# Clean-up of the step-chain helper, the q/k store loop, the attention stage's set-up fills and the expert/combine call layout

A Trainium2 kernel in raw Bass, reviewed for correctness before it was run.

## The reference

~~~python
import numpy as np
import jax
import jax.numpy as jnp
def _softmax(x, axis=-1):
    return jax.nn.softmax(x, axis=axis)
def _gelu(x):
    return jax.nn.gelu(x, approximate=True)
def _silu(x):
    return jax.nn.silu(x)
def _sigmoid(x):
    return jax.nn.sigmoid(x)
def _layernorm(x, axis=-1, eps=1e-5):
    m = jnp.mean(x, axis=axis, keepdims=True)
    v = jnp.var(x, axis=axis, keepdims=True)
    return (x - m) / jnp.sqrt(v + eps)
def _scatter_add(tgt, idx, src, axis=0):
    return tgt.at[idx].add(src)
def _segment_sum(src, seg, n):
    return jax.ops.segment_sum(src, seg, n)
kernel_name = 'mk_adj_ffn_d1_adj_256_5d840a'
def setup_inputs(seed: int = 0):
    np.random.seed(seed)
    _w = jnp.asarray
    def _rec_inputs():
        import jax
        import jax.numpy as jnp
        _gk = jax.random.key(seed)
        x = -0.000929 + 1 * jax.random.normal(jax.random.fold_in(_gk, 1), (4096, 256), jnp.float32)
        _w = (1.0 + jnp.arange(4096, dtype=jnp.float32)) ** -0.5
        _w = _w / _w.mean()
        _pij = jnp.clip(0.00390625 * _w[:, None] * _w[None, :], 0.0, 1.0)
        _a = jax.random.uniform(jax.random.fold_in(_gk, 2), (4096, 4096)) < _pij
        adj = _a.astype(jnp.int32)
        return x, adj
    x, adj = _rec_inputs()
    def _L0_gnn_setup():
        import jax, jax.numpy as jnp
        import numpy as np
        N = 4096
        F_IN = 256
        F_OUT = 64
        H = 4
        ALPHA = 0.2
        NEG_BIG = -9000000000000000.0
        key = jax.random.key(seed)
        k1, k2, k3, k4 = jax.random.split(key, 4)
        x = jax.random.normal(k1, (N, F_IN), dtype=jnp.float32)
        adj = jax.random.randint(k2, (N, N), 0, 2, dtype=jnp.int32)
        limW = float(np.sqrt(6.0 / (F_IN + F_OUT)))
        W = jax.random.uniform(k3, (H, F_IN, F_OUT), jnp.float32, -limW, limW)
        lima = float(np.sqrt(6.0 / (2 * F_OUT + 1)))
        a = jax.random.uniform(k4, (H, 2 * F_OUT, 1), jnp.float32, -lima, lima)
        return {'x': x, 'adj': adj, 'W': W, 'a': a}
    _L0_gnn_all = _L0_gnn_setup()
    _L0_gnn_in = {k: v for k, v in _L0_gnn_all.items() if k in ('W', 'a', )}
    del _L0_gnn_all
    def _L0_ffn_setup():
        import jax, jax.numpy as jnp
        import numpy as np
        B, T, C = (64, 384, 256)
        NH, NKV = (4, 2)
        HD = C // NH
        NREP = NH // NKV
        NE, TOPK = (8, 2)
        HID = int(8 / 3 * C)
        EPS_RMS = 1e-06
        def _rope_tables(t_len):
            inv_freq = 1.0 / 10000.0 ** (np.arange(0, HD, 2, dtype=np.float32) / HD)
            t = np.arange(t_len, dtype=np.float32)
            freqs = np.outer(t, inv_freq)
            emb = np.concatenate([freqs, freqs], axis=-1)
            return (jnp.asarray(np.cos(emb)), jnp.asarray(np.sin(emb)))
        def _rotate_half(x):
            h = x.shape[-1] // 2
            return jnp.concatenate([-x[..., h:], x[..., :h]], axis=-1)
        def _rmsnorm(v, w):
            return v * jax.lax.rsqrt(jnp.mean(v * v, axis=-1, keepdims=True) + EPS_RMS) * w
        key = jax.random.key(seed)
        ks = jax.random.split(key, 10)
        s = lambda k, shape: jax.random.normal(k, shape, jnp.float32) * 0.02
        return {'x': jax.random.normal(ks[0], (B, T, C), jnp.float32), 'ln1_w': jnp.ones((C,), jnp.float32), 'ln2_w': jnp.ones((C,), jnp.float32), 'wq': s(ks[1], (NH * HD, C)), 'wk': s(ks[2], (NKV * HD, C)), 'wv': s(ks[3], (NKV * HD, C)), 'wo': s(ks[4], (C, C)), 'router_w': s(ks[5], (NE, C)), 'w1': s(ks[6], (NE, HID, C)), 'w2': s(ks[7], (NE, C, HID)), 'w3': s(ks[8], (NE, HID, C))}
    _L0_ffn_all = _L0_ffn_setup()
    _L0_ffn_in = {k: v for k, v in _L0_ffn_all.items() if k in ('ln1_w', 'ln2_w', 'wq', 'wk', 'wv', 'wo', 'router_w', 'w1', 'w2', 'w3', )}
    del _L0_ffn_all
    return {
        "x": x,
        "adj": adj,
        "L0_gnn_W": _L0_gnn_in["W"],
        "L0_gnn_a": _L0_gnn_in["a"],
        "L0_ffn_ln1_w": _L0_ffn_in["ln1_w"],
        "L0_ffn_ln2_w": _L0_ffn_in["ln2_w"],
        "L0_ffn_wq": _L0_ffn_in["wq"],
        "L0_ffn_wk": _L0_ffn_in["wk"],
        "L0_ffn_wv": _L0_ffn_in["wv"],
        "L0_ffn_wo": _L0_ffn_in["wo"],
        "L0_ffn_router_w": _L0_ffn_in["router_w"],
        "L0_ffn_w1": _L0_ffn_in["w1"],
        "L0_ffn_w2": _L0_ffn_in["w2"],
        "L0_ffn_w3": _L0_ffn_in["w3"],
    }
def reference(x, adj, L0_gnn_W, L0_gnn_a, L0_ffn_ln1_w, L0_ffn_ln2_w, L0_ffn_wq, L0_ffn_wk, L0_ffn_wv, L0_ffn_wo, L0_ffn_router_w, L0_ffn_w1, L0_ffn_w2, L0_ffn_w3):
    import jax
    import jax.numpy as jnp
    def _L0_gnn_ref(x, adj, W, a):
        import jax, jax.numpy as jnp
        import numpy as np
        N = 4096
        F_IN = 256
        F_OUT = 64
        H = 4
        ALPHA = 0.2
        NEG_BIG = -9000000000000000.0
        Wh = jnp.einsum('nf,hfo->hno', x, W)
        a1 = a[:, :F_OUT, 0]
        a2 = a[:, F_OUT:, 0]
        s1 = jnp.einsum('hno,ho->hn', Wh, a1)
        s2 = jnp.einsum('hno,ho->hn', Wh, a2)
        e = jax.nn.leaky_relu(s1[:, :, None] + s2[:, None, :], ALPHA)
        e = jnp.where(adj[None, :, :] > 0, e, NEG_BIG)
        att = jax.nn.softmax(e, axis=-1)
        h_prime = jnp.einsum('hij,hjo->hio', att, Wh)
        return jnp.transpose(h_prime, (1, 0, 2)).reshape(N, H * F_OUT)
    def _L0_ffn_ref(x, ln1_w, ln2_w, wq, wk, wv, wo, router_w, w1, w2, w3):
        import jax, jax.numpy as jnp
        import numpy as np
        B, T, C = (64, 384, 256)
        NH, NKV = (4, 2)
        HD = C // NH
        NREP = NH // NKV
        NE, TOPK = (8, 2)
        HID = int(8 / 3 * C)
        EPS_RMS = 1e-06
        def _rope_tables(t_len):
            inv_freq = 1.0 / 10000.0 ** (np.arange(0, HD, 2, dtype=np.float32) / HD)
            t = np.arange(t_len, dtype=np.float32)
            freqs = np.outer(t, inv_freq)
            emb = np.concatenate([freqs, freqs], axis=-1)
            return (jnp.asarray(np.cos(emb)), jnp.asarray(np.sin(emb)))
        def _rotate_half(x):
            h = x.shape[-1] // 2
            return jnp.concatenate([-x[..., h:], x[..., :h]], axis=-1)
        def _rmsnorm(v, w):
            return v * jax.lax.rsqrt(jnp.mean(v * v, axis=-1, keepdims=True) + EPS_RMS) * w
        Bx, Tx, Cx = x.shape
        h = _rmsnorm(x, ln1_w)
        q = (h @ wq.T).reshape(Bx, Tx, NH, HD).transpose(0, 2, 1, 3)
        k = (h @ wk.T).reshape(Bx, Tx, NKV, HD).transpose(0, 2, 1, 3)
        v = (h @ wv.T).reshape(Bx, Tx, NKV, HD).transpose(0, 2, 1, 3)
        cos, sin = _rope_tables(Tx)
        cos, sin = (cos[None, None], sin[None, None])
        q = q * cos + _rotate_half(q) * sin
        k = k * cos + _rotate_half(k) * sin
        k = jnp.repeat(k, NREP, axis=1)
        v = jnp.repeat(v, NREP, axis=1)
        scores = jnp.einsum('bhtd,bhsd->bhts', q, k) / jnp.sqrt(jnp.float32(HD))
        causal = jnp.tril(jnp.ones((Tx, Tx), dtype=bool))
        scores = jnp.where(causal[None, None], scores, jnp.float32(-1e+30))
        att = jax.nn.softmax(scores, axis=-1)
        y = jnp.einsum('bhts,bhsd->bhtd', att, v).transpose(0, 2, 1, 3).reshape(Bx, Tx, Cx)
        x = x + y @ wo.T
        flat = _rmsnorm(x, ln2_w).reshape(-1, Cx)
        probs = jax.nn.softmax(flat @ router_w.T, axis=-1)
        tp, ti = jax.lax.top_k(probs, TOPK)
        tp = tp / (jnp.sum(tp, axis=-1, keepdims=True) + 1e-09)
        weights = jnp.sum(tp[..., None] * jax.nn.one_hot(ti, NE, dtype=flat.dtype), axis=1)
        out = jnp.zeros_like(flat)
        for e in range(NE):
            hh = jax.nn.silu(flat @ w1[e].T) * (flat @ w3[e].T)
            out = out + weights[:, e:e + 1] * (hh @ w2[e].T)
        return x + out.reshape(Bx, Tx, Cx)
    x = x + _L0_gnn_ref(_layernorm(x, axis=-1), adj, L0_gnn_W, L0_gnn_a)
    x = x + _L0_ffn_ref((_layernorm(x, axis=-1))[None], L0_ffn_ln1_w, L0_ffn_ln2_w, L0_ffn_wq, L0_ffn_wk, L0_ffn_wv, L0_ffn_wo, L0_ffn_router_w, L0_ffn_w1, L0_ffn_w2, L0_ffn_w3)[0]
    return x
_drawn_inputs = setup_inputs
def setup_inputs(seed=0):
    import zlib
    import numpy as np
    out = dict(_drawn_inputs(seed))
    spreads = {'L0_ffn_ln1_w': (1.0, 0.6), 'L0_ffn_ln2_w': (1.0, 0.6)}
    factors = {'L0_ffn_wq': 8.0,
     'L0_ffn_wk': 8.0,
     'L0_ffn_wv': 8.0,
     'L0_ffn_wo': 7.408,
     'L0_ffn_router_w': 6.143,
     'L0_ffn_w1': 5.516,
     'L0_ffn_w2': 5.44,
     'L0_ffn_w3': 5.446}
    for name, (base, spread) in spreads.items():
        noise = np.random.default_rng([zlib.crc32(name.encode()), seed]).standard_normal(out[name].shape)
        drawn = base * np.exp(spread * noise) if base else spread * noise
        out[name] = jnp.asarray(drawn.astype(out[name].dtype))
    for name, factor in factors.items():
        out[name] = (out[name] * factor).astype(out[name].dtype)
    return out
~~~

## The kernel before

This version passed the check below.

Parts that the change does not touch are left out, as marked.

~~~python
from contextlib import ExitStack
import numpy as np
import concourse.bass as bass
from concourse import mybir
P = 128
N = 4096
C = 256
KC = C // P
NT = N // P
CH = 512
NC = N // CH
TPC = CH // P
H = 4
D = C // H
DA = D + 1
PARTS = 3
GW = PARTS * DA
KV = 2
VW = 2 * (D + 1)
QKW = 6 * P
E = 8
HID = 682
MF = HID // P
MR = HID - MF * P
UPW = MF * 2 * P + 64 + MR
MT = MF + 1
PIECES = MT - 1
EW = (KC * UPW + MT * C + PIECES - 1) // PIECES * PIECES
SLOTS = 2 * N // CH + E - 1
RANK = slice(0, E)
EDGES = slice(E, E + NC)
UPTO = slice(E + NC, E + NC + E * E)
SLOT = slice(E + NC + E * E, E + NC + E * E + SLOTS)
ROW = slice(E + NC + E * E + SLOTS, E + NC + E * E + SLOTS + 1)
PLAN_COLS = ROW.stop
SLOPE = 0.2
ALU = mybir.AluOpType
ACT = mybir.ActivationFunctionType
AX = mybir.AxisListType
F32 = mybir.dt.float32
BF16 = mybir.dt.bfloat16
U32 = mybir.dt.uint32
F32R = mybir.dt.float32r
class Pool:
    def __init__(self, nc, ctx):
        self.nc, self.ctx, self.sems = nc, ctx, []
    def sb(self, name, shape, dt=F32):
        return self.ctx.enter_context(self.nc.sbuf_tensor(name, shape, dt))
    def bank(self, name, dt=F32, banks=1):
        cols = banks * (512 if dt == F32 else 1024)
        return self.ctx.enter_context(self.nc.psum_tensor(name, [P, cols], dt))
    def sem(self, name):
        if not self.sems:
            self.ctx.callback(self.clear)
        self.sems.append(self.nc.alloc_semaphore(name=name))
        return self.sems[-1]
    def clear(self):
        self.nc.clear_and_free_semaphores(self.sems)
        self.nc.all_engine_barrier()
class Chain:
    def __init__(self, eng, sem):
        self.eng, self.sem, self.base, self.n = eng, sem, 0, 0
    def at(self, base):
        self.base, self.n = base, 0
    def step(self, ins):
        self.n += 1
        ins.then_inc(self.sem, 1)
        self.eng.wait_ge(self.sem, self.base + self.n)
def spread(ap, axis, count):
    ap = ap.unsqueeze(axis)
    shape = list(ap.shape)
    shape[axis] = count
    return ap.to_broadcast(shape)
def inverse_root(chain, v, root, y, t, roots_out, n):
    chain.eng.wait_ge(roots_out, n)
    chain.step(chain.eng.reciprocal(y, root))
    chain.step(chain.eng.tensor_tensor(t, y, y, ALU.mult))
    chain.step(chain.eng.tensor_tensor(t, t, v, ALU.mult))
    chain.step(chain.eng.tensor_scalar(t, t, -0.5, 1.5, ALU.mult, ALU.add))
    chain.step(chain.eng.tensor_tensor(y, y, t, ALU.mult))
def graph_prepare(nc, io, keep):
    with ExitStack() as ctx:
        m = Pool(nc, ctx)
        x = m.sb("gp_x", [P, NT, C])
        w = m.sb("gp_w", [P, KC, C + 2 * H])
        w_t = m.sb("gp_wt", [D, H, C])
        a_t = m.sb("gp_a", [D, 2 * H])
        ident = m.sb("gp_ident", [P, P])
        mean_of = m.sb("gp_ones", [P, P])
# ... lines 90 to 96 left out
        xt = m.sb("gp_xt", [P, 2, KC, P])
        wh = m.sb("gp_wh", [P, NT, H, DA])
        rows = m.sb("gp_rows", [H, N])
        cm = m.sb("gp_cmax", [P, H])
# ... lines 101 to 143 left out
        LOADS = 5
        def run(eng, pair):
            with eng.Fori(0, NT // 2 - 1) as i:
                pair(i, False)
            pair(NT // 2 - 1, True)
        @block.sync
        def _(sp):
# ... lines 151 to 157 left out
            sp.wait_ge(rows_kept, NT)
            sp.dma_start(io["s1_rows"], rows[:]).then_inc(stored, 16)
            sp.wait_ge(stored, 16)
        @block.tensor
        def _(pe):
# ... lines 163 to 239 left out
        def _(pool):
            pool.memset(wh[:, :, :, D:DA], 1.0).then_inc(set_up, 1)
            pool.wait_ge(max_done, 1)
            pool.partition_all_reduce(ca[:], cm[:], P, bass.bass_isa.ReduceOp.max).then_inc(all_max, 1)
# ... lines 244 to 313 left out
def graph_attention(nc, io, keep):
    QJ = N // 4
    NP2 = NT // 2
    STEPS = H * NP2
    MASKS = 4
    AHEAD = TPC
    with ExitStack() as ctx:
# ... lines 321 to 350 left out
        TAIL = 12
        COUNTED = TAIL - 1
        TAIL_AT = NP2 - TAIL
# ... lines 354 to 364 left out
        def _(sp):
# ... lines 366 to 369 left out
            def store(c):
                sp.wait_ge(steps, c * (H * COUNTED) + H * COUNTED)
                sp.dma_start(io["x1"][bass.ds(c * CH, CH), :].rearrange("(t p) f -> p t f", p=P), out[:]).then_inc(stored, 16)
            for h in range(H):
                load_rows(0, h)
# ... lines 375 to 381 left out
            store(NC - 1)
            sp.wait_ge(stored, 16 * NC)
        @block.tensor
        def _(pe):
# ... lines 386 to 441 left out
        def _(dve):
            with dve.Fori(0, NC) as c:
# ... lines 444 to 447 left out
                def tail(h, k):
# ... lines 449 to 482 left out
                    elif k == 11:
                        if h == 0:
                            dve.wait_ge(x_in, c * 16 + 16)
                            dve.wait_ge(stored, c * 16)
                        ins = dve.tensor_tensor(out[:, :, cols], te[:, :, 0:D], xr[:, :, cols], ALU.add)
                    ins.then_inc(sums_read if k == 1 else steps, 1)
                def flat(tile):
                    return tile.rearrange("p j i -> p (j i)")
# ... lines 491 to 514 left out
                for k in range(TAIL):
                    tail(H - 1, k)
def products(pe, out, lhs, rhs, start=True, stop=True, shared=False):
    n = len(lhs)
    for k in range(n):
# ... lines 520 to 524 left out
def project_qkv(nc, io, keep):
    with ExitStack() as ctx:
# ... lines 527 to 547 left out
        rh = [m.sb(f"pq_rh{b}", [P, 3, CH], F32R) for b in range(2)]
        rl = [m.sb(f"pq_rl{b}", [P, 3, CH], F32R) for b in range(2)]
        ps_t = [m.bank(f"pq_ps_t{k}") for k in range(KC)]
        ps_a = [m.bank(f"pq_ps_a{b}") for b in range(2)]
# ... lines 552 to 578 left out
        ones_set = m.sem("pq_ones_set")
        moved = [m.sem(f"pq_moved{b}") for b in range(2)]
        stored = m.sem("pq_stored")
        block = ctx.enter_context(nc.Block())
        LOADS = 3
        MOVES = 6
        def run(eng, chunk):
            with eng.Fori(0, NC // 2 - 1) as pair:
                for b in range(2):
                    chunk(pair * 2 + b, b, pair, False)
            for b in range(2):
                chunk(NC - 2 + b, b, NC // 2 - 1, b == 1)
        @block.sync
        def _(sp):
            def load_trig(c, b):
                sp.dma_start(trig[b][:], io["trig"][:, :, bass.ds(c * CH, CH)]).then_inc(trig_in[b], 16)
            def chunk(c, b, pair, last):
                if not last:
                    sp.wait_ge(tb_done, c * 3)
                    sp.wait_ge(ta_done, c * 3)
                    load_trig(c + 1, 1 - b)
                at = bass.ds(c * CH, CH)
                for j in range(3):
                    sp.wait_ge(rh_done, c * 3 + (j + 1))
                    sp.wait_ge(rl_done, c * 3 + (j + 1))
                    high, low = (io["q_high"][j * P:(j + 1) * P, at], io["q_low"][j * P:(j + 1) * P, at]) if j < 2 else (io["k_high"][:, at], io["k_low"][:, at])
                    sp.dma_start(high, rh[b][:, j, :].bitcast(F32)).then_inc(moved[b], 16)
                    sp.dma_start(low, rl[b][:, j, :].bitcast(F32)).then_inc(moved[b], 16)
                sp.wait_ge(vh_done, c + 1)
                sp.wait_ge(vl_done, c + 1)
                tiles = bass.ds(c * TPC, TPC)
                for g in range(KV):
                    sp.dma_start(io["va"][g, :, tiles, :], va[:, tiles, g, :].bitcast(F32)).then_inc(stored, 16)
            for q in range(4):
                sp.dma_start(y[:, 8 * q:8 * q + 8, :], io["x1"].rearrange("(t p) f -> p t f", p=P)[:, 8 * q:8 * q + 8, :]).then_inc(x1_in[q], 16)
                if q == 0:
                    sp.dma_start(raw[:], io["w_qkv"].rearrange("(k p) o -> p k o", p=P)).then_inc(loaded, 16)
                    sp.dma_start(ln1[:], io["ln1"]).then_inc(loaded, 16)
                    sp.dma_start(ident[:], io["ident"]).then_inc(loaded, 16)
            load_trig(0, 0)
            sp.wait_ge(ones_set, 2)
            run(sp, chunk)
            for b in range(2):
                sp.wait_ge(moved[b], 16 * MOVES * (NC // 2))
            sp.wait_ge(stored, 16 * KV * NC)
        @block.gpsimd
        def _(pool):
            pool.memset(va[:, :, :, D:DA].bitcast(F32), 1.0).then_inc(ones_set, 1)
            pool.memset(va[:, :, :, DA + D:VW].bitcast(F32), 0.0).then_inc(ones_set, 1)
            pool.wait_ge(ones_set, 2)
        @block.scalar
        def _(act):
# ... lines 631 to 634 left out
            def chunk(c, b, pair, last):
                act.wait_ge(moved[b], pair * (16 * MOVES))
                for j in range(3):
                    if j == 2 and not last:
                        act.wait_ge(v_done, c)
                        high_part(c + 1, 1 - b)
                    act.wait_ge(rope_done, c * 3 + (j + 1))
                    act.activation(rh[b][:, j, :], ta[:, j, :], ACT.Copy).then_inc(rh_done, 1)
                act.wait_ge(v_done, c + 1)
                act.activation(va[:, bass.ds(c * TPC, TPC), :, 0:D].rearrange("p t g d -> p (t g) d"),
                               ps_v[:].rearrange("p (t g d) -> p (t g) d", g=KV, d=D), ACT.Copy).then_inc(vh_done, 1)
            act.wait_ge(loaded, 16 * LOADS)
            act.activation(wh[:], raw[:], ACT.Copy).then_inc(wh_done, 1)
            act.wait_ge(var_done, 1)
            act.activation(root[:], var[:], ACT.Sqrt).then_inc(root_done, 1)
# ... lines 650 to 687 left out
        def _(dve):
# ... lines 689 to 698 left out
            def chunk(c, b, pair, last):
# ... lines 700 to 702 left out
                dve.wait_ge(trig_in[b], pair * 16 + 16)
                dve.wait_ge(moved[b], pair * (16 * MOVES))
                for j in range(3):
                    if j == 2 and not last:
# ... lines 707 to 715 left out
                    dve.wait_ge(rh_done, c * 3 + (j + 1))
                    dve.tensor_tensor(rl[b][:, j, :], ta[:, j, :], rh[b][:, j, :].bitcast(F32), ALU.subtract).then_inc(rl_done, 1)
                dve.wait_ge(vh_done, c + 1)
                vt = va[:, bass.ds(c * TPC, TPC), :, :].rearrange("p t g d -> p (t g) d")
# ... lines 720 to 722 left out
            dve.wait_ge(wh_done, 1)
            dve.tensor_tensor(wl[:], raw[:], wh[:].bitcast(F32), ALU.subtract).then_inc(wl_done, 1)
            for t in range(NT):
                if t % 8 == 0:
# ... lines 727 to 744 left out
def sequence_attention(nc, io, keep):
    with ExitStack() as ctx:
# ... lines 747 to 794 left out
        y_done = m.sem("sa_y_done")
        stored = [m.sem(f"sa_stored{b}") for b in range(2)]
        block = ctx.enter_context(nc.Block())
        ROUNDS = [(c, b) for c in range(NC) for b in range(2)]
        R = len(ROUNDS)
        first = [[(it, kc, CH if kc < c else (it + 1) * P) for it in range(TPC) for kc in range(c + 1)] for c, _ in ROUNDS]
        second = [[(kt, max(0, kt - c * TPC) * P) for kt in range((c + 1) * TPC)] for c, _ in ROUNDS]
        first_before = [sum(map(len, first[:n])) for n in range(R + 1)]
        second_before = [sum(map(len, second[:n])) for n in range(R + 1)]
        FIRST, SECOND = first_before[R], second_before[R]
        assert FIRST % 2 == 0
        EARLY, MARGIN, BOOST = 5, 1, 2
        def ahead(n, i):
            within, all_ = spread_at(n) - MARGIN + 1 if len(second[n]) > 4 else 1, len(first[n + 1])
            def until(i):
                return 0 if i == 0 else min(all_, BOOST + i * (all_ - BOOST) // within)
            return range(until(i), until(i + 1))
        def spread_at(n):
            return len(second[n]) - (EARLY if len(second[n]) > 4 else 3)
        BLANKED_AT = (7, 11)
        BLANK = SLOTS * CH // KV // len(BLANKED_AT)
        @block.sync
        def _(sp):
            sp.dma_start(ident[:], io["ident"]).then_inc(const_in, 16)
            sp.wait_ge(zeros_set, 1)
            with sp.Fori(0, KV) as g:
                for n, (c, b) in enumerate(ROUNDS):
                    sp.wait_ge(y_done, g * R + (n + 1))
                    sp.dma_start(io["ya"][c * CH:(c + 1) * CH, bass.ds(g * (2 * D) + b * D, D)].rearrange("(t p) d -> p t d", p=P),
                                 yo[n % 2][:]).then_inc(stored[n % 2], 16)
                    if n in BLANKED_AT:
                        at = g * (SLOTS * CH // KV) + BLANKED_AT.index(n) * BLANK
                        sp.dma_start(io["sorted_rows"][bass.ds(at, BLANK), :].rearrange("(p r) f -> p (r f)", p=P), zeros[:]).then_inc(blanked, 16)
            for b in range(2):
                sp.wait_ge(stored[b], 8 * KV * R)
            sp.wait_ge(blanked, 16 * KV * len(BLANKED_AT))
        @block.gpsimd
        def _(pool):
            pool.memset(onesf[:], 1.0).then_inc(ones_set, 1)
            pool.memset(zeros[:], 0.0).then_inc(zeros_set, 1)
            for tile, name in ((identb, "ident"), (late_k, "late_k"), (late_q, "late_q")):
                pool.dma_start(tile[:], io[name]).then_inc(cast_in, 16)
            with pool.Fori(0, KV) as g:
                rows = bass.ds(g * D, D)
                pool.wait_ge(p_used, g * SECOND)
                def load_kv(tiles, done):
                    at = slice(tiles.start * P, tiles.stop * P)
                    pool.dma_start(ks[0:D, at], io["k_high"][rows, at]).then_inc(done, 16)
                    pool.dma_start(ks[D:P, at], io["k_low"][rows, at]).then_inc(done, 16)
                    pool.dma_start(kb[0:D, at], io["k_high"][rows, at]).then_inc(done, 16)
                    pool.dma_start(va[:, tiles], io["va"][bass.ds(g, 1), :, tiles, :].rearrange("g p t d -> (g p) t d")).then_inc(done, 16)
                load_kv(slice(0, TPC), kv_first_in)
                for n, (c, b) in enumerate(ROUNDS):
                    if n >= 3:
                        pool.wait_ge(p_used, g * SECOND + second_before[n - 2])
                    head, at = bass.ds(g * (2 * D) + b * D, D), slice(c * CH, (c + 1) * CH)
                    pool.dma_start(qa[n % 3][0:D, :], io["q_high"][head, at]).then_inc(q_in[n % 3], 16)
                    pool.dma_start(qa[n % 3][D:P, :], io["q_high"][head, at]).then_inc(q_in[n % 3], 16)
                    pool.dma_start(qb[n % 3][0:D, :], io["q_low"][head, at]).then_inc(q_in[n % 3], 16)
                    if n == 1:
                        load_kv(slice(TPC, NT), kv_rest_in)
        @block.tensor
        def _(pe):
# ... lines 858 to 860 left out
            with pe.Fori(0, KV) as g:
                def first_pass(n, some):
# ... lines 863 to 866 left out
                    for i in some:
# ... lines 868 to 871 left out
                        last = pe.matmul(ps[:, 0:cols], qa[n % 3][0:D, it * P:(it + 1) * P], ks[0:D, kc * CH:kc * CH + cols],
                                         start=True, stop=kc < c)
                        if kc == c:
                            last = pe.matmul(ps[:, cols - P:cols], identb[:], late_k[:], start=False, stop=True)
                        last.then_inc(scored[step % 2], 1)
                def spread_shift(n):
                    pe.wait_ge(diag_done, g * (R * TPC) + TPC * (n + 1))
                    pe.wait_ge(shift_done, g * R + n)
                    for it in range(TPC):
                        last = pe.matmul(ps_m[0:DA, it * P:(it + 1) * P], ones[:], dg[:, it, :], start=True, stop=True)
                    last.then_inc(spread_done, 1)
                def scores(n, i):
# ... lines 884 to 887 left out
                    ps, keys = ps_s[step % 3], slice(kt * P, (kt + 1) * P)
                    pe.matmul(ps[:, lo:CH], ks[:, keys], qa[n % 3][:, lo:CH], start=True, stop=False)
                    last = pe.matmul(ps[:, lo:CH], kb[:, keys], qb[n % 3][:, lo:CH], start=False, stop=kt < c * TPC)
                    if kt >= c * TPC:
                        last = pe.matmul(ps[:, lo:lo + P], identb[:], late_q[:], start=False, stop=True)
                    last.then_inc(full_scored, 1)
                def weigh(n, i):
# ... lines 895 to 901 left out
                    pe.matmul(out, low, ph[step % 3][:, lo:CH], start=False, stop=False)
                    pe.matmul(out, high, pl[step % 3][:, lo:CH], start=False, stop=last_kt).then_inc(p_used, 1)
                def turn_back(n):
                    pe.wait_ge(y_kept, g * R + (n + 1))
# ... lines 906 to 915 left out
                for n in range(R):
                    for i in range(len(second[n])):
# ... lines 918 to 925 left out
                        if n + 1 < R:
                            if n == 1 and i == 0:
                                pe.wait_ge(kv_rest_in, g * 64 + 64)
                            first_pass(n + 1, ahead(n, i))
                        if i == 0:
                            pe.wait_ge(y_kept, g * R + n)
                        weigh(n, i)
                        if i == 1 and n > 0:
                            turn_back(n - 1)
                turn_back(R - 1)
        @block.scalar
        def _(act):
# ... lines 938 to 943 left out
            with act.Fori(0, KV) as g:
                def keep_shift(n):
                    act.wait_ge(spread_done, g * R + (n + 1))
                    act.wait_ge(p_used, g * SECOND + (second_before[n - 2] if n >= 3 else 0))
                    act.activation(qb[n % 3][D:DA, :], ps_m[D:DA, :], ACT.Copy).then_inc(shift_done, 1)
                def keep_sums(n):
# ... lines 950 to 952 left out
                def exps(n, i):
                    lo, step = second[n][i][1], second_before[n] + i
                    act.wait_ge(full_scored, g * SECOND + (step + 1))
                    act.activation(ps_s[step % 3][:, lo:CH], ps_s[step % 3][:, lo:CH], ACT.Exp, scale=D ** -0.5).then_inc(exp_done, 1)
                def high_part(n, i):
                    lo, step = second[n][i][1], second_before[n] + i
                    act.wait_ge(exp_done, g * SECOND + (step + 1))
                    act.wait_ge(p_used, g * SECOND + max(0, step - 2))
                    act.activation(ph[step % 3][:, lo:CH], ps_s[step % 3][:, lo:CH], ACT.Copy).then_inc(ph_done, 1)
                keep_shift(0)
                for n in range(R):
                    for i in range(len(second[n])):
                        exps(n, i)
                        if i == spread_at(n) + 1 and n + 1 < R:
                            keep_shift(n + 1)
                        high_part(n, i)
                        if i == 0 and n > 0:
                            keep_sums(n - 1)
                keep_sums(R - 1)
        @block.vector
        def _(dve):
            dve.wait_ge(const_in, 16)
            with dve.Fori(0, KV) as g:
                def maxima(n, some):
                    for i in some:
                        it, kc, cols = first[n][i]
                        step = first_before[n] + i
                        dve.wait_ge(scored[step % 2], g * (FIRST // 2) + (step // 2 + 1))
                        dve.tensor_reduce(mx[n % 2][:, it, kc:kc + 1], ps_n[step % 2][:, 0:cols], AX.X, ALU.max).then_inc(part_max[step % 2], 1)
                def shift(n):
                    c, _ = ROUNDS[n]
                    for w in range(2):
                        dve.wait_ge(part_max[w], g * (FIRST // 2) + (first_before[n + 1] + 1 - w) // 2)
                    dve.tensor_reduce(m4[n % 2][:], mx[n % 2][:, :, 0:c + 1], AX.X, ALU.max).then_inc(max_done, 1)
                    dve.wait_ge(max_done, g * R + (n + 1))
                    dve.wait_ge(spread_done, g * R + n)
                    for it in range(TPC):
                        dve.tensor_scalar(dg[:, it, :], ident[:], m4[n % 2][:, it:it + 1], -1.0, ALU.mult, ALU.mult).then_inc(diag_done, 1)
                def finish(n):
                    dve.wait_ge(y_turned, g * R + (n + 1))
                    px = ps_x[:, 0:TPC * DA].rearrange("p (t d) -> p t d", d=DA)
                    dve.reciprocal(rec[:].unsqueeze(2), px[:, :, D:DA]).then_inc(rec_done, 1)
                    dve.wait_ge(rec_done, g * R + (n + 1))
                    dve.wait_ge(stored[n % 2], g * (8 * R) + 16 * (n // 2))
                    dve.tensor_tensor(yo[n % 2][:], px[:, :, 0:D], spread(rec[:], 2, D), ALU.mult).then_inc(y_done, 1)
                maxima(0, range(len(first[0])))
                shift(0)
                for n in range(R):
                    for i, (kt, lo) in enumerate(second[n]):
# ... lines 1002 to 1005 left out
                        if n + 1 < R:
                            maxima(n + 1, ahead(n, i))
                            if ahead(n, i) and ahead(n, i).stop == len(first[n + 1]):
                                shift(n + 1)
                        if i == 2 and n > 0:
                            finish(n - 1)
                finish(R - 1)
def join_and_route(nc, io, keep):
    with ExitStack() as ctx:
# ... lines 1015 to 1096 left out
        LOADS = 5
# ... lines 1098 to 1136 left out
        def _(pe):
# ... lines 1138 to 1193 left out
            pe.matmul(ps_l[:, 0:NT * E], before[:], picks, start=True, stop=True)
            pe.matmul(ps_g[:, 0:NT * E], ones[:], picks, start=True, stop=True).then_inc(counted, 1)
        @block.scalar
        def _(act):
# ... lines 1198 to 1230 left out
            act.wait_ge(expert_in[0], 16)
            act.activation(keep.wh[0][:], keep.raw[0][:], ACT.Copy).then_inc(expert_high, 1)
        @block.vector
        def _(dve):
# ... lines 1235 to 1323 left out
            dve.wait_ge(expert_high, 1)
            dve.tensor_tensor(keep.wl[0][:], keep.raw[0][:], keep.wh[0][:].bitcast(F32), ALU.subtract).then_inc(expert_low, 1)
def gather_expert(pool, io, keep, slot):
    return pool.indirect_dma_start(keep.raw[slot % 2][:], None, io["w_experts"],
                                   bass.IndirectOffsetOnAxis(keep.owner_row[:, slot:slot + 1], 0))
def experts(nc, io, keep):
    PIECE = EW // PIECES
    TURN_AT = MT - 3
    with ExitStack() as ctx:
# ... lines 1333 to 1367 left out
        def tall(mt):
            return P if mt < MF else MR
        def run(eng, slot):
            with eng.Fori(0, SLOTS // 2) as pair:
                for b in range(2):
                    slot(pair * 2 + b, b, pair, False)
            slot(SLOTS - 1, 0, SLOTS // 2, True)
        @block.sync
        def _(sp):
            def load(s, b):
                sp.dma_start(rows[b][:], io["sorted_rows"][bass.ds(s * CH, CH), :].rearrange("(t p) f -> p t f", p=P)).then_inc(rows_in[b], 16)
            def slot(s, b, pair, last):
# ... lines 1380 to 1383 left out
                sp.wait_ge(out_dve, s + 1)
                sp.dma_start(io["expert_rows"][bass.ds(s * CH, CH), :].rearrange("(t p) f -> p t f", p=P), out[b][:]).then_inc(stored[b], 16)
            sp.dma_start(ident[:], io["ident"]).then_inc(loaded, 16)
            sp.dma_start(ln2[:], io["ln2"]).then_inc(loaded, 16)
            load(0, 0)
            run(sp, slot)
            sp.wait_ge(stored[0], 16 * (SLOTS // 2 + 1))
            sp.wait_ge(stored[1], 16 * (SLOTS // 2))
        @block.gpsimd
        def _(pool):
# ... lines 1394 to 1399 left out
        def _(pe):
            def turn(s, b, pair, k):
                if k == 0:
                    pe.wait_ge(rows_in[b], pair * 16 + 16)
                for it in range(TPC):
                    last = pe.transpose(ps_x[k][:, it * P:(it + 1) * P], rows[b][:, it, k * P:(k + 1) * P], ident[:])
                last.then_inc(turned, 1)
            def up(b, mt):
                if mt < MF:
                    parts = ((ps_g[mt % 2][:], mt * 2 * P, P), (ps_u[mt % 2][:], (mt * 2 + 1) * P, P))
                else:
                    parts = ((ps_g[mt % 2][0:64 + MR, :], mt * 2 * P, 64 + MR),)
                for ps, at, cols in parts:
                    last = products(pe, ps, [(keep.wh[b][:, k * UPW + at:k * UPW + at + cols],
                                              keep.wl[b][:, k * UPW + at:k * UPW + at + cols]) for k in range(KC)],
                                    [(xh[b][:, k, :], xl[b][:, k, :]) for k in range(KC)])
                last.then_inc(up_done, 1)
            def down(b, mt):
                n, at = tall(mt), KC * UPW + mt * C
                for it in range(TPC):
                    tok = slice(it * P, (it + 1) * P)
                    last = products(pe, ps_o[it // 2][:, (it % 2) * C:(it % 2 + 1) * C], [(ph[mt % 3][0:n, tok], pl[mt % 3][0:n, tok])],
                                    [(keep.wh[b][0:n, at:at + C], keep.wl[b][0:n, at:at + C])], start=mt == 0 and it % 2 == 0, stop=mt == MT - 1, shared=True)
                last.then_inc(used, 1)
            def slot(s, b, pair, last):
                for mt in range(MT):
                    if mt + 1 < MT:
                        pe.wait_ge(prod_done, s * MT + mt)
                        up(b, mt + 1)
                    elif not last:
                        pe.wait_ge(low_split, s * PIECES + PIECES)
                        pe.wait_ge(xl_done, s * KC + 2 * KC)
                        pe.wait_ge(prod_done, s * MT + mt)
                        up(1 - b, 0)
                    if mt == TURN_AT and not last:
                        for k in range(KC):
                            turn(s + 1, 1 - b, pair + b, k)
                    if mt == 0:
                        pe.wait_ge(out_act, s)
                        pe.wait_ge(out_dve, s)
                    pe.wait_ge(pl_done, s * MT + (mt + 1))
                    down(b, mt)
            pe.wait_ge(loaded, 32)
            for k in range(KC):
# ... lines 1444 to 1448 left out
        def _(act):
            def hidden(base, mt):
                act.wait_ge(up_done, base + (mt + 1))
                if mt < MF:
                    act.activation(silu[mt % 2][:], ps_g[mt % 2][:], ACT.Silu).then_inc(silu_done, 1)
                else:
                    act.activation(silu[mt % 2][64:64 + MR, :], ps_g[mt % 2][0:MR, :], ACT.Silu).then_inc(silu_done, 1)
                act.wait_ge(prod_done, base + (mt + 1))
                act.activation(ph[mt % 3][0:tall(mt), :], prod[mt % 2][0:tall(mt), :], ACT.Copy).then_inc(ph_done, 1)
            def split_rows(s, b, k):
                act.wait_ge(turned, s * KC + (k + 1))
                act.activation(xh[b][:, k, :], ps_x[k][:], ACT.Copy, scale=ln2[:, k:k + 1]).then_inc(xh_done, 1)
            def slot(s, b, pair, last):
                for mt in range(MT):
                    if mt > 0:
                        hidden(s * MT, mt)
                    if mt < PIECES and not last:
                        if mt == 0:
                            act.wait_ge(used, s * MT)
                            act.wait_ge(expert_in[1 - b], pair * 16 + 16 * b)
                        at = slice(mt * PIECE, (mt + 1) * PIECE)
                        act.activation(keep.wh[1 - b][:, at], keep.raw[1 - b][:, at], ACT.Copy).then_inc(high_split, 1)
                    if mt == TURN_AT + 1 and not last:
                        for k in range(KC):
                            split_rows(s + 1, 1 - b, k)
                if not last:
                    hidden(s * MT + MT, 0)
                act.wait_ge(used, s * MT + MT)
                act.wait_ge(stored[b], pair * 16)
                act.activation(out[b][:, 0:2, :], ps_o[0][:].rearrange("p (t f) -> p t f", t=2), ACT.Copy).then_inc(out_act, 1)
            act.wait_ge(loaded, 32)
# ... lines 1480 to 1484 left out
        def _(dve):
            def hidden(base, mt):
                n = tall(mt)
                dve.wait_ge(silu_done, base + (mt + 1))
                if mt < MF:
                    dve.tensor_tensor(prod[mt % 2][:], silu[mt % 2][:], ps_u[mt % 2][:], ALU.mult).then_inc(prod_done, 1)
                else:
                    dve.tensor_tensor(prod[mt % 2][0:MR, :], silu[mt % 2][64:64 + MR, :], ps_g[mt % 2][64:64 + MR, :],
                                      ALU.mult).then_inc(prod_done, 1)
                dve.wait_ge(ph_done, base + (mt + 1))
                dve.tensor_tensor(pl[mt % 3][0:n, :], prod[mt % 2][0:n, :], ph[mt % 3][0:n, :].bitcast(F32),
                                  ALU.subtract).then_inc(pl_done, 1)
# ... lines 1497 to 1500 left out
            def slot(s, b, pair, last):
                for mt in range(MT):
                    if mt > 0:
                        hidden(s * MT, mt)
                    if mt < PIECES and not last:
                        at = slice(mt * PIECE, (mt + 1) * PIECE)
                        dve.wait_ge(high_split, s * PIECES + (mt + 1))
                        dve.tensor_tensor(keep.wl[1 - b][:, at], keep.raw[1 - b][:, at], keep.wh[1 - b][:, at].bitcast(F32),
                                          ALU.subtract).then_inc(low_split, 1)
                    if mt == TURN_AT + 1 and not last:
                        for k in range(KC):
                            split_rows(s + 1, 1 - b, k)
                if not last:
                    hidden(s * MT + MT, 0)
                dve.wait_ge(used, s * MT + MT)
                dve.wait_ge(stored[b], pair * 16)
                dve.tensor_copy(out[b][:, 2:TPC, :], ps_o[1][:].rearrange("p (t f) -> p t f", t=2)).then_inc(out_dve, 1)
            for k in range(KC):
# ... lines 1519 to 1521 left out
def combine(nc, io, keep):
    RING = 4
    with ExitStack() as ctx:
# ... lines 1525 to 1529 left out
        added = m.sem("cb_added")
        stored = m.sem("cb_stored")
        block = ctx.enter_context(nc.Block())
        @block.gpsimd
        def _(pool):
            for t in range(NT):
                if t >= RING:
                    pool.wait_ge(added, t - RING + 1)
                for r in range(2):
                    pool.indirect_dma_start(got[t % RING][r][:], None, io["expert_rows"],
                                            bass.IndirectOffsetOnAxis(keep.place[:, r, t:t + 1], 0)).then_inc(row_in[t % RING][r], 16)
        @block.vector
        def _(dve):
            for t in range(NT):
                for r, done in enumerate((half, added)):
                    dve.wait_ge(row_in[t % RING][r], 16 * (t // RING + 1))
                    if r == 1:
                        dve.wait_ge(half, t + 1)
                    dve.scalar_tensor_tensor(y[:, t, :], got[t % RING][r][:], keep.share[:, r, t:t + 1], y[:, t, :],
                                             ALU.mult, ALU.add).then_inc(done, 1)
        @block.sync
        def _(sp):
            for c in range(NC):
                sp.wait_ge(added, (c + 1) * TPC)
                sp.dma_start(io["out"][c * CH:(c + 1) * CH, :].rearrange("(t p) f -> p t f", p=P), y[:, c * TPC:(c + 1) * TPC, :]).then_inc(stored, 16)
            sp.wait_ge(stored, 16 * NC)
class Keep:
    pass
def scratch(nc, io):
    for name, shape in (("s1_rows", [H, N]), ("x1", [N, C]), ("q_high", [C, N]), ("q_low", [C, N]), ("k_high", [KV * D, N]),
                        ("k_low", [KV * D, N]), ("va", [KV, P, NT, VW]), ("ya", [N, C]),
                        ("sorted_rows", [SLOTS * CH, C]), ("expert_rows", [SLOTS * CH, C])):
        if name not in io:
            io[name] = nc.dram_tensor(name, shape, F32, kind="Internal").ap()
def build(nc, io):
    scratch(nc, io)
    keep = Keep()
    with ExitStack() as ctx:
        g = Pool(nc, ctx)
        keep.s1 = g.sb("s1", [P, NT, H])
        keep.s2 = g.sb("s2", [P, NT, H])
        keep.e1 = g.sb("e1", [P, NT, H])
        keep.f1 = g.sb("f1", [P, NT, H])
        keep.mean = g.sb("mean_wh", [P, C])
        keep.ge = g.sb("ge", [P, NT * H, GW], BF16)
        keep.gf = g.sb("gf", [P, NT * H, GW], BF16)
# ... lines 1576 to 1578 left out
    with ExitStack() as ctx:
# ... lines 1580 to 1586 left out
        keep.raw = [g.sb(f"expert_raw{b}", [P, EW]) for b in range(2)]
        keep.wh = [g.sb("expert_high0", [P, EW], F32R)]
        keep.wl = [g.sb("expert_low0", [P, EW], F32R)]
        join_and_route(nc, io, keep)
        keep.wh.append(g.sb("expert_high1", [P, EW], F32R))
        keep.wl.append(g.sb("expert_low1", [P, EW], F32R))
        experts(nc, io, keep)
        combine(nc, io, keep)
def lay_out(inputs):
# ... lines 1596 to 1605 left out
    pieces += [wk, turned(wk), wv]
    up = np.zeros((E, C, UPW), w1.dtype)
    for t in range(MF):
        rows = slice(t * P, (t + 1) * P)
# ... lines 1610 to 1624 left out
    trig = np.stack([np.tile(cos, (P // D, 1)), np.tile(sin, (P // D, 1))], axis=1).astype(np.float32)
# ... lines 1626 to 1653 left out
def kernel(**inputs):
# ... lines 1655 to 1658 left out
    io = {name: nc.dram_tensor(name, a.shape, mybir.dt.from_np(a.dtype), kind="ExternalInput").ap() for name, a in arrays.items()}
    io["out"] = nc.dram_tensor("out", [N, C], F32, kind="ExternalOutput").ap()
# ... lines 1661 to 1663 left out
~~~

## The change

The version tidies a kernel that already works. It drops the base offset from the `Chain` helper, so that each chain counts its steps from zero, and it selects the q or k scratch tensors by name and row instead of through a long conditional. It moves the zero fill used to blank `sorted_rows` from the GPSIMD queue to the Vector queue, so that GPSIMD reaches its casting loads sooner while Vector would only be waiting for constants. The remaining edits break long lines in the expert and combine stages.

~~~diff
--- before.py
+++ after.py
@@ -58,15 +58,13 @@
         self.nc.clear_and_free_semaphores(self.sems)
         self.nc.all_engine_barrier()
 class Chain:
     def __init__(self, eng, sem):
-        self.eng, self.sem, self.base, self.n = eng, sem, 0, 0
-    def at(self, base):
-        self.base, self.n = base, 0
+        self.eng, self.sem, self.n = eng, sem, 0
     def step(self, ins):
         self.n += 1
         ins.then_inc(self.sem, 1)
-        self.eng.wait_ge(self.sem, self.base + self.n)
+        self.eng.wait_ge(self.sem, self.n)
 def spread(ap, axis, count):
     ap = ap.unsqueeze(axis)
     shape = list(ap.shape)
     shape[axis] = count
@@ -600,11 +598,11 @@
                 at = bass.ds(c * CH, CH)
                 for j in range(3):
                     sp.wait_ge(rh_done, c * 3 + (j + 1))
                     sp.wait_ge(rl_done, c * 3 + (j + 1))
-                    high, low = (io["q_high"][j * P:(j + 1) * P, at], io["q_low"][j * P:(j + 1) * P, at]) if j < 2 else (io["k_high"][:, at], io["k_low"][:, at])
-                    sp.dma_start(high, rh[b][:, j, :].bitcast(F32)).then_inc(moved[b], 16)
-                    sp.dma_start(low, rl[b][:, j, :].bitcast(F32)).then_inc(moved[b], 16)
+                    to, row = ("q", j * P) if j < 2 else ("k", 0)
+                    sp.dma_start(io[to + "_high"][row:row + P, at], rh[b][:, j, :].bitcast(F32)).then_inc(moved[b], 16)
+                    sp.dma_start(io[to + "_low"][row:row + P, at], rl[b][:, j, :].bitcast(F32)).then_inc(moved[b], 16)
                 sp.wait_ge(vh_done, c + 1)
                 sp.wait_ge(vl_done, c + 1)
                 tiles = bass.ds(c * TPC, TPC)
                 for g in range(KV):
@@ -830,9 +828,8 @@
             sp.wait_ge(blanked, 16 * KV * len(BLANKED_AT))
         @block.gpsimd
         def _(pool):
             pool.memset(onesf[:], 1.0).then_inc(ones_set, 1)
-            pool.memset(zeros[:], 0.0).then_inc(zeros_set, 1)
             for tile, name in ((identb, "ident"), (late_k, "late_k"), (late_q, "late_q")):
                 pool.dma_start(tile[:], io[name]).then_inc(cast_in, 16)
             with pool.Fori(0, KV) as g:
                 rows = bass.ds(g * D, D)
@@ -970,8 +967,9 @@
                             keep_sums(n - 1)
                 keep_sums(R - 1)
         @block.vector
         def _(dve):
+            dve.memset(zeros[:], 0.0).then_inc(zeros_set, 1)
             dve.wait_ge(const_in, 16)
             with dve.Fori(0, KV) as g:
                 def maxima(n, some):
                     for i in some:
@@ -1418,9 +1416,10 @@
                 n, at = tall(mt), KC * UPW + mt * C
                 for it in range(TPC):
                     tok = slice(it * P, (it + 1) * P)
                     last = products(pe, ps_o[it // 2][:, (it % 2) * C:(it % 2 + 1) * C], [(ph[mt % 3][0:n, tok], pl[mt % 3][0:n, tok])],
-                                    [(keep.wh[b][0:n, at:at + C], keep.wl[b][0:n, at:at + C])], start=mt == 0 and it % 2 == 0, stop=mt == MT - 1, shared=True)
+                                    [(keep.wh[b][0:n, at:at + C], keep.wl[b][0:n, at:at + C])],
+                                    start=mt == 0 and it % 2 == 0, stop=mt == MT - 1, shared=True)
                 last.then_inc(used, 1)
             def slot(s, b, pair, last):
                 for mt in range(MT):
                     if mt + 1 < MT:
@@ -1550,9 +1549,10 @@
         @block.sync
         def _(sp):
             for c in range(NC):
                 sp.wait_ge(added, (c + 1) * TPC)
-                sp.dma_start(io["out"][c * CH:(c + 1) * CH, :].rearrange("(t p) f -> p t f", p=P), y[:, c * TPC:(c + 1) * TPC, :]).then_inc(stored, 16)
+                to = io["out"][c * CH:(c + 1) * CH, :].rearrange("(t p) f -> p t f", p=P)
+                sp.dma_start(to, y[:, c * TPC:(c + 1) * TPC, :]).then_inc(stored, 16)
             sp.wait_ge(stored, 16 * NC)
 class Keep:
     pass
 def scratch(nc, io):
~~~

## The check

The check is the build for the chip, then a run in the instruction-level simulator with its race detector on. The run must end, and the outputs must be finite and agree with the reference within bounds. The ways it can end:

A. it passes
B. a data race: two accesses to the same memory (SBUF, PSUM or DRAM) that nothing orders, a PSUM bank conflict among them
C. a semaphore race: a wait that different increments can meet, or an increment or clear that is not ordered with a wait and can change what the wait sees
D. deadlock or hang: instructions wait on each other for ever, whether the build finds the cycle, the simulator stops, or the run times out
E. NaN or inf turns up in an output or on the way
F. wrong values: finite, but they differ from the reference by more than the check allows
G. a read of memory that was never written or still holds another tile's data, or an access out of bounds
H. the build refuses the kernel: no space, an operand or instruction that the hardware rules do not allow, or a check of the builder such as low-precision accumulation
I. the chip stops the program with an error

## The review, before the run

**Zero fill on another engine (`sequence_attention`).** This is the only edit that moves an instruction.
- Writer: `dve.memset(zeros[:], 0.0).then_inc(zeros_set, 1)`, the first Vector instruction of the block and outside its `Fori`. It therefore runs once and raises the semaphore to exactly 1.
- Reader: the sync queue's `dma_start(io["sorted_rows"]..., zeros[:])`, at n = 7 and n = 11 in each of two trips.
- Order: `sp.wait_ge(zeros_set, 1)` stands before the sync loop. The increment rides on the memset itself, so it marks completion. The old GPSIMD increment is gone, so one increment meets one wait.
- `zeros` is not written again in the code shown, so the four DMAs that read it need no further protection.

**Size and dtype of the fill.** SLOTS = 2·4096/512 + 7 = 23. BLANK = 23·512/2/2 = 2944 rows, or 23 rows of 256 per partition, which is 5888 elements. The sync DMA goes to an F32 tensor, and the Trainium skill's "DMA: Bandwidth & Descriptors" says that a casting DMA must be issued from GpSimd. So `zeros` must be F32, and a Vector memset of F32 in SBUF is ordinary. Four pieces of 2944 cover 11776 = 23·512 rows, as before.

**Earlier use of the same SBUF bytes.** `zeros` may lie where the projection stage kept data. `Pool.clear` ends with `all_engine_barrier()`, which holds Vector as much as it held GPSIMD. The projection's sync program also waits for all of `moved` and `stored` before it ends.

**Deadlock from the new order.** The memset waits on nothing, so Vector reaches `dve.wait_ge(const_in, 16)` a little later. The sync queue issues the `ident` load before it waits for `zeros_set`, so `const_in` does not depend on the fill. There is no cycle.

**GPSIMD after the removal.** `onesf` still raises `ones_set`, and the three casting loads still raise `cast_in` by 48 in all. No GPSIMD wait in the visible code counted the removed fill.

**Vector against the GPSIMD port.** A contended shared port can delay descriptor generation, but it cannot change data or order.

**q/k stores (`project_qkv`).** For j = 0 and 1 the names are `q_high` and `q_low`, with rows 0:128 and 128:256. For j = 2 they are `k_high` and `k_low`, rows 0:128. The k tensors have KV·D = 2·64 = 128 rows, so `0:P` equals the old `:`. All four names come from `scratch`. Each chunk still issues six DMAs, which gives 96 on `moved[b]`, matching `16 * MOVES`. The high store still comes before the low one, and both still follow the waits on `rh_done` and `rl_done`. `to` and `row` are locals and shadow nothing used later.

**`Chain`.** The constructor set `base` to 0 and only `at` changed it. Without a call to `at`, `self.base + self.n` equals `self.n` at every step. `inverse_root` uses only `step` and `eng`. A surviving call to `at` in one of the omitted stretches would raise an AttributeError while the kernel is being built. The visible device loops (q/k chunks, attention rounds, expert slots) use explicit products such as `g * R + (n + 1)`, not a chain with a base. This is the place that deserves the least trust, because the omitted code cannot be read here.

**Experts and combine.** `products(...)` receives the same arguments, including `start=mt == 0 and it % 2 == 0`, so the accumulation groups in `ps_o` are unchanged. In combine, `to` names the same access pattern that was written inline. `stored` still reaches 16·NC.

**Numerics and uninitialised reads.** No arithmetic changes. `sorted_rows` is still blanked before the stage ends, by `sp.wait_ge(blanked, 16 * KV * len(BLANKED_AT))` = 64, from four DMAs of 16 each.

Chances: A 93%, B 2%, C 0.5%, D 0.5%, E 0.5%, F 0.5%, G 0.5%, H 2%, I 0.5%.

Forecast: A.

## The result

The version passed the check.

## Which parts matter

Each of these was run through the same check:

- the change without its part at lines 62 to 64 (from `self.eng, self.sem, self.base, self.n = eng, sem, 0, 0`) of the kernel before: passed the check
- the change without its part at lines 604 to 606 (from `high, low = (io["q_high"][j * P:(j + 1) * P, at], io["q_low"][j * P:(j`) of the kernel before: passed the check
- the change without its part at lines 1422 to 1554 (from `[(keep.wh[b][0:n, at:at + C], keep.wl[b][0:n, at:at + C])], start=mt =`) of the kernel before: passed the check

## Why

The change moves one instruction and restates the rest. The version passed, so build, race detector, end of run and values all held.

**The zero fill.** `dve.memset(zeros[:], 0.0).then_inc(zeros_set, 1)` stands before `dve.wait_ge(const_in, 16)` and outside the Vector `Fori`, so it runs once and raises `zeros_set` to 1. The sync queue reads `zeros` only after `sp.wait_ge(zeros_set, 1)`, which stands before its own loop. The increment is attached to the memset itself, so it marks completion. The old GPSIMD fill went together with its increment, so one writer and one increment meet the wait.

Of three nearby slips, the first and the last would break this; none was run.
- Leaving the GPSIMD line in place would give two unordered writers, and either increment could satisfy a wait for 1.
- Putting the fill inside the Vector `Fori` would write `zeros` again in the second trip, and the sync wait, met once, would not by itself order that second write against the first trip's DMAs that read it; that order would rest on the waits for `stored` in `finish(14)` and `finish(15)`, which cover later stores of the same sync queue.
- Dropping the increment would leave sync at `sp.wait_ge(zeros_set, 1)`, ahead of its loop. No `yo` store would be issued, and Vector would later stop in `finish(2)`, which in the first trip waits for 16 on `stored[0]`.

**No cycle with the constants.** In code order, sync issues the `ident` load that raises `const_in`, then waits for `zeros_set`. Vector fills `zeros`, then waits for `const_in`. The load precedes sync's wait and the fill precedes Vector's wait, so neither holds the other. A cycle would need both orders turned round: the load behind the `zeros_set` wait and the fill behind the `const_in` wait (not run).

**Coverage.** `SLOTS` is 23 and `BLANK` is 23·512/2/2 = 2944 rows. Rounds 7 and 11 both exist among the 16 rounds, so two trips issue four DMAs, which cover 11776 rows, all of `sorted_rows`. The final wait for `16 * KV * len(BLANKED_AT)` is 64 and matches them.

**The `Chain` helper.** `base` started at 0 and, in the code shown, only `at` changed it. The full version removes `at` and built, so no call to it was executed during the build. Without such a call `self.base + self.n` equals `self.n`. A chain stepped inside a device loop that set its base through `at` would have failed at the missing method. The run with lines 62 to 64 left as they were also passed.

**The q/k stores.** For j = 0 and 1, `row` is 0 and 128 in the q tensors. For j = 2 it is 0 in the k tensors, which have `KV * D` = 128 rows, so `row:row + P` covers what `:` covered. The six stores per chunk still give 96 on `moved[b]`, as `MOVES = 6` expects. Using `j * P` for k too would have addressed rows 256 to 383 of a 128-row tensor (not run). The run with the old form passed as well.

**Line breaks.** In `experts` and `combine`, the arguments and the access pattern are the same, and the run without these edits passed.

**What is not settled.** No run isolates the moved fill. All three partial runs contain it, so they show that it is compatible with the old form of each part that was left out, not that it helps. The listed line ranges also do not include the changed wait in `step`, so no listed run restores `self.base + self.n`. The declaration of `zeros` is among the omitted lines; its F32 type is inferred from the sync-queue DMA into an F32 tensor. No timing is shown.

## On a chip

The simulator pass does not show whether the move saves time on a chip. The Trainium skill's "VectorE: DVE Perf Modes" gives a memset as one cycle per element, so 5888 elements keep Vector busy for about 6.1 µs at 0.96 GHz; whether that is hidden behind the constant load is not shown by any run.

## The review in hindsight

The forecast was right. The step that decided it was the tracing of `zeros_set`: "The increment rides on the memset itself, so it marks completion. The old GPSIMD increment is gone, so one increment meets one wait." Together with the check that sync issues the `ident` load before it waits, this closed both the race and the deadlock for the only instruction that moved.

The review named the `Chain` helper as the place of least trust, because a call to `at` in omitted lines would stop the build. The passing build closes that doubt. The 2% given to a refused build was a fair price for it.

One point was stated more loosely than it could have been. "A contended shared port can delay descriptor generation" was not followed by a check of whether this memset takes the shared port at all. The conclusion about data and order does not depend on it.

## What to carry to other kernels

When an instruction moves from one queue to another, check that its semaphore increment moves with it and that the old one is gone. Then check that it still runs as often as the wait counts, and that nothing ahead of it on the new queue depends on the waiter. When a helper loses a state variable, look for every setter of that variable; removing the setter method makes a forgotten caller fail during the build instead of waiting for a wrong count. When indexing is merged across tensors, compare the row range with each tensor's own size.
